# A change to a kernel

A Trainium2 kernel in raw Bass. Each change is traced through the code before it is run; then its result is given, and at the end why.

## The inputs

From the reference program:

~~~python
kernel_name = 'mk_gnn_ffn_d2_gnn_r16_0528b3'
~~~

The reference program's inputs, by name, type and shape:

~~~text
x: float32 [3125, 256]
src: int32 [50000]
dst: int32 [50000]
edge_type_16: int32 [50000]
edge_weight1: float32 [50000, 1]
L0_gnn_weight: float32 [16, 256, 256]
L0_ffn_gate_w: float32 [256, 16]
L0_ffn_gate_b: float32 [16]
L0_ffn_w1: float32 [16, 256, 512]
L0_ffn_w2: float32 [16, 256, 512]
L0_ffn_w3: float32 [16, 512, 256]
L1_gnn_W1: float32 [256, 256]
L1_gnn_a_src1: float32 [8, 32]
L1_gnn_a_dst1: float32 [8, 32]
L1_gnn_b1: float32 [256]
L1_gnn_W2: float32 [256, 256]
L1_gnn_a_src2: float32 [8, 32]
L1_gnn_a_dst2: float32 [8, 32]
L1_gnn_b2: float32 [256]
L1_ffn_sW1: float32 [256, 256]
L1_ffn_sb1: float32 [256]
L1_ffn_sW2: float32 [256, 128]
L1_ffn_sb2: float32 [128]
L1_ffn_sW3: float32 [128, 256]
L1_ffn_sb3: float32 [256]
L1_ffn_eW1: float32 [4, 256, 128]
L1_ffn_eb1: float32 [4, 128]
L1_ffn_eW2: float32 [4, 128, 64]
L1_ffn_eb2: float32 [4, 64]
L1_ffn_eW3: float32 [4, 64, 256]
L1_ffn_eb3: float32 [4, 256]
L1_ffn_gW: float32 [256, 4]
L1_ffn_gb: float32 [4]
~~~

## The kernel

This version passes the check below. Parts that the changes do not touch are left out, as marked.

~~~python
from contextlib import ExitStack
from itertools import islice
import concourse.bass as bass
from concourse import mybir
F32 = mybir.dt.float32
BF16 = mybir.dt.bfloat16
F32R = mybir.dt.float32r
I32 = mybir.dt.int32
U32 = mybir.dt.uint32
ALU = mybir.AluOpType
ACT = mybir.ActivationFunctionType
AX = mybir.AxisListType.X
P = 128
N = 3125
NT = 25
NP = NT * P
E = 50000
EW = 2 * P
ET = 196
S = 224
NS = NT + 1
SU = ET + NT
D = 256
R = 16
BIG = 1.0e30
CH = 8
CC = 2 * CH
NG4 = 4
NCH = S // CH
HW = 33
MSG = 8 * HW
ROW = MSG + 8
HID = 512
MT = (2 * NP + R * (P - 1)) // P
GT = 5
NGR = NT // GT
NG = 8
LAG = 7
GS = 4
# ... lines 40 to 45 stand in the diff
    def __init__(self, sem):
        self.sem = sem
        self.n = 0
    def put(self, ins):
        ins.then_inc(self.sem, 1)
        self.n += 1
        return self.n
# ... lines 53 to 60 left out
def build(nc, a, out):
    with ExitStack() as ctx:
        def sb(name, shape, dt=F32):
            return ctx.enter_context(nc.sbuf_tensor(name, shape, dt))
        def sem(name):
            return ctx.enter_context(nc.semaphore(name))
        def sems(name, n):
            return [sem(f"{name}{i}") for i in range(n)]
        def dram(name, shape, dt=F32):
            return nc.dram_tensor(name, shape, dt, kind="Internal").ap()
        vec, act, ten, pool, sync = nc.vector, nc.scalar, nc.tensor, nc.gpsimd, nc.sync
        PS = ctx.enter_context(nc.psum_tensor("banks", [P, 8, 512], F32))
        B = [PS[:, i, :] for i in range(8)]
        XS = dram("xs", [1 + NP, D])
        YS = dram("ys", [2 * KTH + MT * P, D])
        TR = dram("tr", [NP * R, D])
        HT = [dram(f"ht{i}", [NP, ROW]) for i in range(2)]
        names = ("src", "dst", "rel", "nrm")
        SE = {k: dram("se_" + k, [ET, EW], F32 if k == "nrm" else I32) for k in names}
        RD = dram("rd", [S, EW])
        DLD = dram("dld", [S, EW], BF16)
# ... lines 82 to 85 left out
        XT = sb("XT", [P, 2, NP])
        ident = sb("ident", [P, P])
        iorow = sb("iorow", [P, P])
        iocol = sb("iocol", [P, 1])
        iorowb = sb("iorowb", [P, P], BF16)
        onec = sb("onec", [P, 1])
        epsc = sb("epsc", [P, 1])
        ioi = sb("ioi", [P, P], I32)
        ioc = sb("ioc", [P, 1], I32)
        ios = sb("ios", [P, 4], I32)
        idx1T = sb("idx1T", [P, 512], I32)
        srcT = sb("srcT", [P, 512], I32)
        nrmT = sb("nrmT", [P, 512])
# ... lines 99 to 109 stand in the diff
            pass
        with nc.sbuf_tensor("below", [P, PARTS2_AT], F32):
            with nc.sbuf_tensor("parts2", [P, PARTS2], F32R) as parts2:
                pass
        arena = sb("arena", [P, ARENA])
        top = [0]
        def take(n, dt=F32):
            v = arena[:, top[0]:top[0] + n]
            top[0] += n
            assert top[0] <= ARENA, top[0]
            return v if dt == F32 else v.bitcast(dt)
# ... lines 121 to 126 left out
        dv, ac, pl = Own(sem("own_dve")), Own(sem("own_act")), Own(sem("own_pool"))
# ... lines 128 to 133 left out
        k_io, k_id, k_ok = sem("k_io"), sem("k_id"), sem("k_ok")
# ... lines 135 to 163 left out
        def dve_norm(L, before, keep=None, after=None):
            for g in range(NGR + 1):
# ... lines 166 to 181 left out
                for i in range((g - 1) * GT, g * GT):
                    if keep is None and i > 3:
                        vec.wait_ge(tp_ok, L + i - 3)
                    dst = xn[:, i % 4, :] if keep is None else keep[:, i, :]
# ... lines 186 to 197 left out
        def pe_norm(L, keep=None, then=None):
# ... lines 199 to 211 left out
        def act_norm(L, then=None):
# ... lines 213 to 240 left out
        flagf = take(2)
# ... lines 242 to 246 left out
        RW, RL = 125, 400
        ahead = [take(RL, dt=I32)[0:RW] for _ in range(2)]
        worse = take(RL)[0:RW]
        top[0] = base1
# ... lines 251 to 255 left out
        tf = take(2)
        ti = take(2, dt=I32)
        df = take(2)
        d128 = take(2)
        drow = take(EW)
        diag = take(2 * P).rearrange("p (g c) -> p g c", g=2)
# ... lines 262 to 268 stand in the diff
        tabs = [(i1, idx1T), (sf, srcT), (rows["nrm"], nrmT), (dl, dlT), (ne[:, :, 1:EW + 1], laT)]
        d_w, d_tr = sems("d_w", 4), sems("d_tr", 2)
        wh_ok, wl_ok = sem("wh_ok"), sem("wl_ok")
# ... lines 272 to 278 stand in the diff
        tr_rows = TR.rearrange("(n r) d -> n (r d)", r=R)
        def sp_weights():
# ... lines 281 to 285 left out
            sync.dma_start(ahead[0], a["dst"].rearrange("(p j) -> p j", j=RL)).then_inc(d_ch, 16)
            sync.dma_start(ahead[1][0:RW - 1, :], a["dst"][1:E - RL + 1].rearrange("(p j) -> p j", j=RL)).then_inc(d_ch, 16)
            sync.dma_start(ahead[1][RW - 1:RW, 0:RL - 1], a["dst"][E - RL + 1:E].rearrange("(p j) -> p j", p=1)).then_inc(d_ch, 16)
            sync.dma_start(ahead[1][RW - 1:RW, RL - 1:RL], a["dst"][E - 1:E].rearrange("(p j) -> p j", p=1)).then_inc(d_ch, 16)
        def act_weights():
            for g in range(4):
                q = slice(4 * g, 4 * g + 4)
                act.wait_ge(d_w[g], 32)
                act.copy(whi[:, :, q, :], wraw[:, :, q, :]).then_inc(wh_ok, 1)
# ... lines 295 to 326 left out
        def pe_rows(i):
            c = i % NX
            ten.wait_ge(xl_ok, i + 1)
            for j in range(8):
# ... lines 331 to 343 left out
                for n, (x, k, w) in enumerate(terms):
                    mm = ten.matmul(B[b][:, :], x[c][:, k, :], w[:, k, 2 * j:2 * j + 2, :].rearrange("p r d -> p (r d)"),
# ... lines 346 to 370 left out
        top[0] = base_sort
        VB = 3136
# ... lines 373 to 384 stand in the diff
            eng.load([reg], flagi[0:1, 0:1])
            with eng.If_ne(reg, 0):
                eng.wait_ge(d_tr[0], 64)
                eng.wait_ge(d_tr[1], 64)
                body()
        def pool_sort():
            for k in names:
                pool.dma_start(raw[k], inputs[k].rearrange("(p j) -> p j", j=RL)).then_inc(s_in, 16)
            pool.iota(Vi, [[1, VB]], base=0, channel_multiplier=0).then_inc(s_io, 1)
            pool.wait_ge(s_pos, 5)
            pool.wait_ge(d_cp, 192)
            for j in range(RL):
                pool.indirect_dma_start(REC, bass.IndirectOffsetOnAxis(ap=pi[:, j:j + 1], axis=0), recv["dst"][:, j, :],
                                        None).then_inc(s_rec, 16)
            pool.wait_ge(s_rec, 16 * RL)
            pool.dma_start(recv["dst"].rearrange("p j k -> p (j k)"),
                           REC.rearrange("(p j) k -> p (j k)", j=RL)).then_inc(s_back, 16)
            pool.wait_ge(s_raw, 4)
# ... lines 403 to 409 stand in the diff
                ten.wait_ge(s_hi, RL) if t == 0 else ten.wait_ge(s_wd, t)
                ten.matmul(B[6][:, 0:448], ones0, H[:, c:c + 448], start=True, stop=True)
                ten.matmul(B[7][:, 0:448], upper0, H[:, c:c + 448], start=True, stop=True).then_inc(s_mm, 1)
            ten.wait_ge(s_raw, 4)
        def dve_sort():
            own = Own(sem("sort_own"))
            def step(ins):
                vec.wait_ge(own.sem, own.put(ins))
            vec.wait_ge(s_in, 64)
            vec.wait_ge(s_io, 1)
            step(vec.memset(H, 0.0))
            step(vec.memset(carry, 0.0))
            step(vec.tensor_copy(Kf, raw["dst"]))
            step(vec.tensor_copy(V, Vi))
            for j in range(RL):
                vec.scalar_tensor_tensor(H[0:RW], V[0:RW], Kf[:, j:j + 1], H[0:RW], ALU.is_equal, ALU.add).then_inc(s_hi, 1)
# ... lines 426 to 441 left out
            for n, k in enumerate(names):
                vec.tensor_copy(recv[k][:, :, n], raw[k]).then_inc(s_pos, 1)
            vec.wait_ge(s_pos, 5)
            vec.wait_ge(s_back, 16)
            for n, k in enumerate(names):
                vec.tensor_copy(raw[k], recv[k][:, :, n]).then_inc(s_raw, 1)
        def pe_tables(i):
            if i == 2:
                ten.wait_ge(k_ok, WORSE)
                ten.matmul(B[7][0:1, 0:1], flagf[0:RW, 0:1], ones0[0:RW, 0:1], start=True, stop=True).then_inc(e_pe, 1)
            elif i == 3:
                unsorted(ten, pe_sort)
            elif i == 4:
                ten.wait_ge(k_ok, DIAG)
                for g in range(2):
                    ten.matmul(B[6][:, g * P:(g + 1) * P], ones0, diag[:, g, :], start=True, stop=True).then_inc(e_pe, 1)
# ... lines 458 to 463 stand in the diff
                    b = 6 + n % 2
                    if n == 0:
                        ten.wait_ge(q_ok, 9)
                    if n > 1:
                        ten.wait_ge(tb_ok, n - 1)
                    for g in range(4):
                        mm = ten.transpose(B[b][:, g * P:(g + 1) * P], src[:, g // 2, g % 2 * P:(g % 2 + 1) * P], ident[:, :])
                    mm.then_inc(e_pe, 1)
        def dve_tables(i):
            def step(ins):
                vec.wait_ge(dv.sem, dv.put(ins))
            if i == 2:
                vec.wait_ge(e_pe, 1)
                vec.tensor_copy(flagi[0:1, :], B[7][0:1, 0:1]).then_inc(k_ok, 1)
# ... lines 478 to 483 stand in the diff
                vec.wait_ge(d_rw, 32)
                step(vec.tensor_copy(ff, fi))
                step(vec.scalar_tensor_tensor(ff, sio, float(P), ff, ALU.mult, ALU.add))
                for g in range(2):
                    vec.tensor_scalar(diag[:, g, :], ident[:, :], ff[:, g:g + 1], None, ALU.mult).then_inc(k_ok, 1)
            elif i == 4:
                vec.wait_ge(e_pe, 3)
# ... lines 491 to 496 stand in the diff
                vec.tensor_scalar(df, df, float(NT), None, ALU.min).then_inc(k_ok, 1)
                vec.wait_ge(k_ok, SHIFT)
                dv.put(vec.tensor_scalar(d128, df, float(P), None, ALU.mult))
            elif i == 5:
                vec.wait_ge(e_pe, 5)
# ... lines 502 to 514 stand in the diff
                vec.tensor_copy(dlb, dl).then_inc(q_ok, 1)
                vec.tensor_tensor(ne[:, :, 1:EW], dl[:, :, 1:EW], dl[:, :, 0:EW - 1], ALU.not_equal).then_inc(q_ok, 1)
                vec.wait_ge(q_ok, 8)
                vec.tensor_scalar(rr, ne[:, :, 0:EW], -BIG, None, ALU.mult).then_inc(q_ok, 1)
            elif i == 7:
                for n, (src, dst) in enumerate(tabs):
                    vec.wait_ge(e_pe, 6 + n)
                    vec.tensor_copy(dst[:, :].rearrange("p (g s a) -> p g a s", g=2, a=2),
                                    B[6 + n % 2].rearrange("p (g a s) -> p g a s", g=2, a=2)).then_inc(tb_ok, 1)
        def pool_tables():
            unsorted(pool, pool_sort)
            pool.wait_ge(d_cp, 192)
# ... lines 527 to 534 stand in the diff
                                            bass.IndirectOffsetOnAxis(ap=ti[0:m, g:g + 1], axis=0)).then_inc(d_rw, 16)
        def sp_tables(i):
            if i == 7:
                sync.wait_ge(q_ok, 9)
                for src, dst in ((rr, RD), (dlb, DLD)):
                    sync.dma_start(dst[0:P, :], src[:, 0, :]).then_inc(d_dl, 16)
                    sync.dma_start(dst[P:S, :], src[0:S - P, 1, :]).then_inc(d_dl, 16)
# ... lines 542 to 556 left out
                dve_tables(i)
        def bank(eng, name):
# ... lines 559 to 607 stand in the diff
                    n = s % NG
                    if s >= NG:
                        vec.wait_ge(gm_ok, (s - NG) // GS + 1)
                    for h in range(2):
                        q = 2 * s + h
                        vec.tensor_scalar(OHr[:, n, h, :], iorow[:, :], dlT[:, q:q + 1], nrmT[:, q:q + 1], ALU.is_equal,
                                          ALU.mult).then_inc(oh_r, 1)
                if s >= LAG:
                    q = s - LAG
                    if q % CH == 0:
                        xo.load(q)
                    if q:
                        vec.wait_ge(ga_ok, q)
                    o = xf[:, bass.ds(xo.at(q), D)]
# ... lines 622 to 628 stand in the diff
        top[0] = LATER
        wx2 = [take(2 * 272).rearrange("p (k c) -> p k c", k=2) for _ in range(2)]
        bb2 = [take(D) for _ in range(2)]
        tad = take((NS + CH) * 8)
        raw_at = top[0]
# ... lines 634 to 649 left out
        top[0] = base0
# ... lines 651 to 668 left out
        both, sums, first = ([take(n * R) for n in (HALF, NT - HALF)] for _ in range(3))
# ... lines 670 to 687 left out
        top[0] = max(top[0], ix_at + NT * P + NT * 2 * MT)
# ... lines 689 to 705 left out
        def step(ins):
            vec.wait_ge(dv.sem, dv.put(ins))
# ... lines 708 to 726 left out
        def dve_route(b, t0, t1):
# ... lines 728 to 733 left out
            io = rows_of(iorow[:, 0:R], n)
# ... lines 735 to 829 left out
        def pe_routing():
            def logits(i):
# ... lines 832 to 835 left out
                for k in range(2):
                    mm = ten.matmul(B[b][:, n * R:(n + 1) * R], XT[:, k, i * P:(i + 1) * P], gw[:, k, :], start=(k == 0),
# ... lines 838 to 842 left out
            for b in range(2):
                mm = ten.matmul(B[4][:, 0:R], ones, last(b).rearrange("p r o -> p (r o)"), start=(b == 0), stop=(b == 1))
# ... lines 845 to 847 left out
            for k in range(2):
                ten.wait_ge(ix_ok, 2 * k + 2)
                for i in range(NT):
                    mm = ten.matmul(B[0][:, 0:2 * MT], ohp[:, k, i, :], ohj[:, k, i, :], start=(k == 0 and i == 0),
# ... lines 852 to 953 left out
        def pe_up(j):
# ... lines 955 to 957 left out
            for bank, W, done, used in ((c, W1, u1_ok, si_ok), (2 + c, W2, u2_ok, hd_ok)):
                if j > 1:
                    ten.wait_ge(used, j - 1)
                for h in range(4):
                    for k in range(2):
                        mm = ten.matmul(B[bank][:, h * P:(h + 1) * P], W[b][:, k, h * P:(h + 1) * P], xTt[c][:, k, :],
                                        start=(k == 0), stop=(k == 1))
                mm.then_inc(done, 1)
        def pe_down(j):
# ... lines 967 to 972 left out
            for n, (x, w, h) in enumerate(terms):
                mm = ten.matmul(B[4 + c][:, 0:D], x[c][:, h * P:(h + 1) * P], w[c][:, h, :], start=(n == 0), stop=(n == 11))
# ... lines 975 to 1030 left out
        def dve_combine(g):
            vec.wait_ge(d_cb[g % 2], 32 * (g // 2 + 1))
            for i in range(g * GT, g * GT + GT):
                y = YB[g % 2][:, :, i % GT, :]
                step(vec.scalar_tensor_tensor(X[:, i, :], y[:, 0], m8[:, i, 0:1], X[:, i, :], ALU.mult, ALU.add))
                vec.scalar_tensor_tensor(X[:, i, :], y[:, 1], m8[:, i, 1:2], X[:, i, :], ALU.mult, ALU.add).then_inc(cb_ok, 1)
# ... lines 1037 to 1043 stand in the diff
        acc3 = ACC.rearrange("p (n c) -> p n c", c=HW)
        NW_ = NS + CH
# ... lines 1046 to 1050 left out
        ft = take(NW_ * 8)
        TB = take(NW_ * 24, dt=BF16)
# ... lines 1053 to 1064 stand in the diff
        assert top[0] <= LATER, (top[0], LATER)
        O = [Gall[:, i * 5 * D:(i + 1) * 5 * D].rearrange("p (t c) -> p t c", c=D) for i in range(3)]
        O2 = [Gall[:, (3 + i) * 5 * D:(4 + i) * 5 * D].rearrange("p (t c) -> p t c", c=D) for i in range(3)]
        LOW = NT * R + NT * 8
        mo_ = Offsets(vec, rm, 8, (NS - 1) * 8)
# ... lines 1070 to 1085 stand in the diff
            return min(CH, SU - c * CH)
        def pe_project(L):
            def go(i):
# ... lines 1089 to 1093 left out
                for k in range(2):
                    mm = ten.matmul(B[b][:, 0:272], XT[:, k, i * P:(i + 1) * P], wx2[L][:, k, :], start=(k == 0), stop=(k == 1))
                mm.then_inc(pm_ok, 1)
            return go
        def act_project(L):
            def go(i):
# ... lines 1100 to 1103 left out
                if n:
                    act.wait_ge(d_ht[b], 16 * n)
                act.wait_ge(pm_ok, NT * L + i + 1)
                act.copy(hst[:, b, 0:MSG].rearrange("p (h c) -> p h c", c=HW)[:, :, 0:32],
                         B[b][:, 0:D].rearrange("p (h c) -> p h c", c=32)).then_inc(p2_ok, 1)
                act.copy(hst[:, b, MSG:ROW], B[b][:, D:D + 8]).then_inc(p2_ok, 1)
                act.copy(tad[:, i * 8:(i + 1) * 8], B[b][:, D + 8:D + 16]).then_inc(pj_ok, 1)
            return go
        def sp_project(L):
            for i in range(NT):
                sync.wait_ge(p2_ok, 2 * (NT * L + i + 1))
                sync.dma_start(HT[L][i * P:(i + 1) * P, :], hst[:, i % 4, :]).then_inc(d_ht[i % 4], 16)
# ... lines 1116 to 1149 stand in the diff
                    act.wait_ge(oh_ok, k - 1)
                    act.wait_ge(mx_ok, k - 1)
                for j in range(CC):
                    q = c * CC + j
# ... lines 1154 to 1156 left out
            def widen(c):
                b, k = c % 2, L * NCH + c
                act.wait_ge(ob_ok, k + 1)
                if c > 1:
                    act.wait_ge(half_ok, turn(L, c - 2))
                act.copy(OH[b], OHb[b]).then_inc(oh_ok, 1)
            masks(0)
            for i in range(-2, NCH):
                n, q = i + 1, i + 2
                if 0 <= q < NCH:
                    scores(q)
                if 0 <= n < NCH:
                    if n:
                        act.wait_ge(f_in, L * (NCH - 1) + n)
                        act.activation(fc, fc, ACT.Exp).then_inc(f_ok, 1)
# ... lines 1172 to 1187 stand in the diff
                ten.wait_ge(sp_ok, k + 1)
                ten.wait_ge(ot_ok, k + 1)
                if c:
# ... lines 1191 to 1197 stand in the diff
                b, k = c % 2, L * NCH + c
                ten.wait_ge(scan_ok, k + 1)
                for n in range(2):
                    t = ten.transpose(B[7][:, EW + n * 8 * CH:EW + (n + 1) * 8 * CH], SC[:, n * P:(n + 1) * P],
                                      ident[0:8 * CH, 0:8 * CH])
# ... lines 1203 to 1207 left out
                for j in range(CC):
                    n = 25 * (j // 2)
                    mm = ten.matmul(B[6][:, n:n + 25], OHb[b][:, j, :], SB[:, j, 0:25], start=(j % 2 == 0), stop=(j % 2 == 1))
                mm.then_inc(mx_ok, 1)
            def products(c, j0, j1):
                b, k = c % 2, L * NCH + c
                for j in range(j0, min(j1, steps_of(c))):
                    n, t = j % 4, SU * L + c * CH + j
                    ten.wait_ge(w_ok, CH * k + j + 1)
                    if j == 0:
# ... lines 1218 to 1225 stand in the diff
                c, n, q = i, i + 1, i + 2
                c_on, n_on, q_on = (0 <= k < NCH for k in (c, n, q))
                if q_on:
                    last = scores(q)
                if n_on:
                    to_.load(n * CH)
# ... lines 1232 to 1235 left out
                last.then_inc(half_ok, 1)
                if q_on:
                    maxima(q)
                if n_on:
                    products(n, 0, 4).then_inc(pr_ok, 1)
        def thirds(place, src, rest, last, n):
            def put(go, ready):
                ins = go()
                ins.wait_op(dv.sem, ready, "sem-ge")
                return ins
# ... lines 1246 to 1257 left out
        def dve_gat(L):
# ... lines 1259 to 1324 left out
            def values(c):
# ... lines 1326 to 1341 left out
                state["max"] = after_own(vec.tensor_copy(Mo, M[:, bass.ds(mo_.at(c * CH), 8)]), state["max"])
                yield
                for j in range(CH):
                    if j == 0:
                        vec.wait_ge(vv_ok, k + 1)
                    o = M[:, bass.ds(mo_.at(c * CH + j), 8)]
                    state["max"] = after_own(vec.tensor_tensor(o, o, VV[:, j, :], ALU.max), state["max"])
                    yield
            def weights_of(c):
# ... lines 1351 to 1357 stand in the diff
                for t in (16, 32):
                    vec.wait_ge(dv.sem, v)
# ... lines 1360 to 1368 left out
                vec.tensor_tensor(e4, e4, pe[:, :, :, 40:48], ALU.subtract).then_inc(ee_ok, 1)
                yield
                vec.wait_ge(ee_ok, k + 1)
                vec.tensor_scalar(EE, EE, 0.0, None, ALU.min).then_inc(x_in, 1)
# ... lines 1373 to 1384 stand in the diff
                if c:
                    vec.wait_ge(f_ok, L * (NCH - 1) + c)
                    vec.wait_ge(ad_ok, SU * L + c * CH)
                    o = ACC[:, bass.ds(ao_.at(c * CH), MSG)].rearrange("p (h c) -> p h c", c=HW)
                    f = fc.rearrange("p (h o) -> p h o", o=1).to_broadcast([P, 8, HW])
                    state["rescaled"] = dv.put(vec.tensor_tensor(o, o, f, ALU.mult))
            state["max"] = dv.put(vec.memset(M, -BIG))
            first = dv.put(vec.memset(lo_, 0.0))
            for _ in thirds(lambda t: TB3[:, :, 16 * t:16 * t + 8], heads_of(tad), heads_of(ft), dv.sem, first):
# ... lines 1394 to 1468 left out
        top[0] = base0
# ... lines 1470 to 1478 left out
        top[0] = PARTS2_AT
# ... lines 1480 to 1486 left out
        rel = [nrmT, dlT, laT, srcT[:, :].bitcast(F32)]
# ... lines 1488 to 1490 left out
        at = raw_at
# ... lines 1492 to 1553 left out
        def pe_last_norm():
            def logits(i):
                terms = [(x, k, w) for x, w in ((xhi3, 0), (xhi3, 1), (xlo3, 0)) for k in range(2)]
                for n, (x, k, w) in enumerate(terms):
                    mm = ten.matmul(B[0][:, i * 4:(i + 1) * 4], x[:, k, i * P:(i + 1) * P], gWp[w][:, k, :], start=(n == 0),
                                    stop=(n == 5))
                mm.then_inc(lg_ok, 1)
            for i in range(NT):
# ... lines 1562 to 1564 left out
                src = xn[:, i % 4, :]
# ... lines 1566 to 1571 left out
        def dve_gates():
# ... lines 1573 to 1583 left out
            io = iorow[:, 0:8].rearrange("p (o r) -> p o r", o=1).to_broadcast([P, NT, 8])
# ... lines 1585 to 1611 left out
        def pe_unit(tc, n):
# ... lines 1613 to 1615 left out
            if n == ROWS:
                if tc == 0:
                    ten.wait_ge(wg_ok, 1)
                for i in range(nn // P):
                    mm = ten.transpose(unit_bank(m)[0:8, i * P:(i + 1) * P], wts[:, tc * 4 + i, :], ident[:, :])
# ... lines 1621 to 1624 left out
            if n in PAIR:
                q = n - PAIR[0]
                ten.wait_ge(v_ok, UNITS * tc + ROWS + 1)
                for w, end in ((wTh, 0), (wTl, 1)):
                    mm = ten.matmul(B[(7, 0)[q]][:, 0:nn], sel[0:8, q].rearrange("p h c -> p (h c)"), w[tc % 2][0:8, 0:nn],
# ... lines 1630 to 1633 left out
            for j, ((wh, wl), (xh, xl)) in enumerate(parts_):
                ten.matmul(unit_bank(m)[:, 0:nn], wh, xh, start=(j == 0), stop=False)
                ten.matmul(unit_bank(m)[:, 0:nn], wh, xl, start=False, stop=False)
                mm = ten.matmul(unit_bank(m)[:, 0:nn], wl, xh, start=False, stop=(j == 1))
# ... lines 1638 to 1679 left out
        def pe_outputs(tc):
            ten.wait_ge(l_ok, lows(tc, PAIR[1]))
            for q in range(width(tc) // P):
# ... lines 1683 to 1689 left out
                for n, ((xh, xl), (wh, wl)) in enumerate(pairs):
                    ten.matmul(o, xh, wh, start=(n == 0), stop=False)
                    ten.matmul(o, xh, wl, start=False, stop=False)
                    mm = ten.matmul(o, xl, wh, start=False, stop=(n == 3))
# ... lines 1694 to 1864 left out
~~~

## The check

Each version is built for the chip and then run in the instruction-level simulator with its race detector on. The run must end, and the outputs must be finite and agree with the reference within bounds. A version can fail by a data race, a semaphore race, a deadlock, NaN or inf, wrong values, a read of memory that it has not written, or a refusal by the build. The simulator fills memory that was never written with NaN and refuses most reads of bytes that still belong to an earlier tile.

## Change 1, to the kernel above

~~~diff
--- before.py
+++ after.py
@@ -40,6 +40,9 @@
 NW = 3
 HALF = 15
 NX = 3
+RB = 40
+RG = 25
+GIVEN0 = (4 - RG) % 4
 KTH = 4096
 WHOLE = 12582912.0
 class Own:
@@ -99,11 +102,13 @@
         dlT = sb("dlT", [P, 512])
         laT = sb("laT", [P, 512])
         doff = {m: sb(f"doff{m}", [1, S], I32) for m in (8, 48, D, MSG)}
+        slot_r, slot_g, need = (sb(n, [1, S], I32) for n in ("slot_r", "slot_g", "need"))
+        given = sb("given", [1, 64], I32)
         bns = sb("bns", [P, 10, 6])
         mv = sb("mv", [P, NT, 2])
         rstd = sb("rstd", [P, NT])
         xn = sb("xn", [P, 4, D])
-        ARENA = 34344
+        ARENA = 34296
         PARTS = 2 * 2 * R * D + 2 * NX * 2 * P
         PARTS2_AT, PARTS2 = 12216, 16234
         with nc.sbuf_tensor("parts", [P, PARTS], F32R) as parts:
@@ -262,7 +267,10 @@
         junk = take(EW)
         def pair(n, dt=F32):
             return take(n, dt=dt).rearrange("p (g c) -> p g c", g=2)
-        rows = {k: pair(512, F32 if k == "nrm" else I32) for k in names}
+        by_step = ("dst", "nrm")
+        rows = {k: pair(512, F32 if k == "nrm" else I32) for k in by_step}
+        by_block = {k: pair(512, I32) for k in ("src", "rel")}
+        brow, bmod = take(S)[0:1], take(S)[0:1]
         i1, sf, dl = pair(512), pair(512), pair(512)
         dlb = pair(256, BF16)
         ne, rr = pair(2 * (EW + 1)), pair(512)
@@ -272,7 +280,7 @@
         d_cp, d_ch = sem("d_cp"), sem("d_ch")
         xl_ok, tm_ok, ev_ok = sem("xl_ok"), sem("tm_ok"), sem("ev_ok")
         e_pe, ti_ok, d_rw, d_dl = (sem(n) for n in ("e_pe", "ti_ok", "d_rw", "d_dl"))
-        tb_ok, q_ok = sem("tb_ok"), sem("q_ok")
+        tb_ok, q_ok, rb_ok, d_rb = sem("tb_ok"), sem("q_ok"), sem("rb_ok"), sem("d_rb")
         inputs = {"src": a["src"], "dst": a["dst"], "rel": a["edge_type_16"], "nrm": a["edge_weight1"].rearrange("e o -> (e o)")}
         full = (ET - 1) * EW
         rest = E - full
@@ -373,12 +381,12 @@
         V, H, cur, hits = (take(VB) for _ in range(4))
         Vi = hits.bitcast(I32)
         raw = {k: take(RL, dt=(F32 if k == "nrm" else I32))[0:RW] for k in names}
-        Kf, pf = take(RL)[0:RW], take(RL)[0:RW]
+        Kf, pf = (xn.rearrange("p a d -> p (a d)")[0:RW, i * RL:(i + 1) * RL] for i in range(2))
         pi = pf.bitcast(I32)
         carry = take(2)
         recv = {k: (H if k == "nrm" else H.bitcast(I32))[0:RW, 0:4 * RL].rearrange("p (j k) -> p j k", k=4) for k in names}
-        s_in, s_rec, s_back, s_se, s_io, s_hi, s_mm, s_pos, s_raw, s_wd = (sem("sort_" + n) for n in (
-            "in", "rec", "back", "se", "io", "hist", "mm", "pos", "raw", "used"))
+        s_in, s_rec, s_back, s_se, s_io, s_hi, s_mm, s_pos, s_raw, s_wd, s_end = (sem("sort_" + n) for n in (
+            "in", "rec", "back", "se", "io", "hist", "mm", "pos", "raw", "used", "end"))
         def unsorted(eng, body):
             eng.wait_ge(k_ok, FLAG)
             reg = eng.alloc_register("unsorted")
@@ -403,7 +411,8 @@
             for k in names:
                 pool.dma_start(SE[k].rearrange("t c -> (t c)")[0:E].rearrange("(p j) -> p j", j=RL), raw[k]).then_inc(s_se, 16)
             pool.wait_ge(s_se, 64)
-            pool.memset(flagf[:, 1:2], 0.0)
+            pool.memset(flagf[:, 1:2], 0.0).then_inc(s_end, 1)
+            pool.wait_ge(s_end, 1)
         def pe_sort():
             ten.wait_ge(k_id, UPPER)
             for t, c in enumerate(range(0, VB, 448)):
@@ -458,6 +467,8 @@
             elif i == 5:
                 ten.wait_ge(k_ok, SHIFT)
                 for g in range(2):
+                    ten.matmul(B[7][0:1, EW + g * P:EW + (g + 1) * P], tf[:, g:g + 1], ident[:, :], start=True, stop=True)
+                for g in range(2):
                     ten.matmul(B[7][0:1, g * P:(g + 1) * P], df[:, g:g + 1], ident[:, :], start=True, stop=True).then_inc(e_pe, 1)
             elif i == 7:
                 for n, (src, dst) in enumerate(tabs):
@@ -478,6 +489,8 @@
             elif i == 3:
                 unsorted(vec, dve_sort)
                 vec.memset(fi, 1000000).then_inc(k_ok, 1)
+                for k in by_block:
+                    vec.memset(by_block[k][:, 1, :], 0).then_inc(rb_ok, 1)
                 n0 = dv.put(vec.tensor_copy(sio, ios[:, 0:2]))
                 vec.wait_ge(dv.sem, n0)
                 n1 = dv.put(vec.tensor_scalar(thr, sio, float(P), float(P), ALU.mult, ALU.add))
@@ -491,6 +504,11 @@
                 for g in range(2):
                     step(vec.tensor_scalar(junk[:, 0:ET], B[6][:, 0:ET], thr[:, g:g + 1], None, ALU.is_lt, ALU.add,
                                            accum_out=cnt0[:, g:g + 1]))
+                n = (ET - GIVEN0 + 3) // 4
+                first = bmod[0:1, 0:n]
+                step(vec.tensor_scalar(first, B[6][0:1, GIVEN0:ET:4], 1.0 / P, 0.5 / P - 0.5, ALU.mult, ALU.add))
+                step(vec.tensor_scalar(first, first, WHOLE, None, ALU.add))
+                dv.put(vec.tensor_scalar(given[:, 0:n], first, -WHOLE, None, ALU.add))
                 step(vec.tensor_scalar(tf, cnt0, -1.0, 0.0, ALU.add, ALU.max))
                 vec.tensor_copy(ti, tf).then_inc(ti_ok, 1)
                 step(vec.tensor_tensor(df, sio, tf, ALU.subtract))
@@ -502,13 +520,26 @@
                 step(vec.tensor_copy(drow[0:1, :], B[7][0:1, 0:EW]))
                 for m in doff:
                     dv.put(vec.tensor_scalar(doff[m][:, :], drow[0:1, 0:S], float(m), None, ALU.mult))
-                for k in names:
+                for k in by_step:
                     vec.memset(rows[k][:, 1, :], 0.0 if k == "nrm" else 0).then_inc(ti_ok, 1)
                 vec.memset(ne[:, :, 0:1], 1.0).then_inc(q_ok, 1)
                 vec.memset(ne[:, :, EW:EW + 1], 1.0).then_inc(q_ok, 1)
-                vec.wait_ge(d_rw, 160)
-                vec.scalar_tensor_tensor(i1, rows["src"], float(R), rows["rel"], ALU.mult, ALU.add).then_inc(q_ok, 1)
-                vec.tensor_copy(sf, rows["src"]).then_inc(q_ok, 1)
+                step(vec.tensor_copy(brow, B[7][0:1, EW:EW + S]))
+                step(vec.tensor_scalar(bmod, brow, 1.0 / RG, 0.5 / RG - 0.5, ALU.mult, ALU.add))
+                step(vec.tensor_scalar(bmod, bmod, WHOLE, None, ALU.add))
+                step(vec.tensor_scalar(bmod, bmod, -WHOLE, None, ALU.add))
+                step(vec.scalar_tensor_tensor(bmod, bmod, -float(RG), brow, ALU.mult, ALU.add))
+                step(vec.tensor_scalar(slot_g[:, :], bmod, float(2 * ROW), None, ALU.mult))
+                step(vec.tensor_scalar(bmod, brow, 1.0 / RB, 0.5 / RB - 0.5, ALU.mult, ALU.add))
+                step(vec.tensor_scalar(bmod, bmod, WHOLE, None, ALU.add))
+                step(vec.tensor_scalar(bmod, bmod, -WHOLE, None, ALU.add))
+                step(vec.scalar_tensor_tensor(bmod, bmod, -float(RB), brow, ALU.mult, ALU.add))
+                dv.put(vec.tensor_scalar(slot_r[:, :], bmod, float(2 * D), None, ALU.mult))
+                dv.put(vec.tensor_scalar(need[:, :], brow, 1.0, None, ALU.add))
+                vec.wait_ge(d_rb, 64)
+                vec.scalar_tensor_tensor(i1, by_block["src"], float(R), by_block["rel"], ALU.mult, ALU.add).then_inc(q_ok, 1)
+                vec.tensor_copy(sf, by_block["src"]).then_inc(q_ok, 1)
+                vec.wait_ge(d_rw, 96)
                 for g in range(2):
                     vec.tensor_scalar(dl[:, g, :], rows["dst"][:, g, :], d128[:, g:g + 1], None, ALU.subtract).then_inc(q_ok, 1)
                 vec.wait_ge(q_ok, 6)
@@ -527,8 +558,12 @@
             pool.wait_ge(k_ok, FIRSTS)
             pool.dma_start(fi[:, 0:1], SE["dst"][0:P, 0:1], allow_slow_non_contiguous=True).then_inc(d_rw, 16)
             pool.dma_start(fi[0:ET - P, 1:2], SE["dst"][P:ET, 0:1], allow_slow_non_contiguous=True).then_inc(d_rw, 16)
-            pool.wait_ge(ti_ok, 5)
-            for k in names:
+            pool.wait_ge(rb_ok, 2)
+            for k in by_block:
+                pool.dma_start(by_block[k][:, 0, :], SE[k][0:P, :]).then_inc(d_rb, 16)
+                pool.dma_start(by_block[k][0:ET - P, 1, :], SE[k][P:ET, :]).then_inc(d_rb, 16)
+            pool.wait_ge(ti_ok, 3)
+            for k in by_step:
                 for g in range(2):
                     m = P if g == 0 else S - P
                     pool.indirect_dma_start(rows[k][0:m, g, :], None, SE[k],
@@ -559,49 +594,65 @@
             return [[eng.alloc_register(f"{name}{k}_{i}") for i in range(CH)] for k in range(2)]
         class Offsets:
             def __init__(self, eng, regs, mult, most):
-                self.eng, self.regs, self.mult, self.most = eng, regs, mult, most
+                self.eng, self.regs, self.most = eng, regs, most
+                self.table = doff[mult] if mult in doff else slot_g
             def load(self, s0):
-                self.eng.load(self.regs[(s0 // CH) % 2], doff[self.mult][0:1, s0:s0 + CH])
+                self.eng.load(self.regs[(s0 // CH) % 2], self.table[0:1, s0:s0 + CH])
             def at(self, s):
                 return self.eng.snap(self.regs[(s // CH) % 2][s % CH], min_val=0, max_val=self.most)
-        rv, rm, rt, rp = bank(vec, "rv"), bank(vec, "rm"), bank(vec, "rt"), bank(ten, "rp")
+        rv, rm, rt, rp, rw = bank(vec, "rv"), bank(vec, "rm"), bank(vec, "rt"), bank(ten, "rp"), bank(ten, "rw")
+        rg, ra = bank(vec, "rg"), bank(act, "ra")
         top[0] = base0
-        Gr = take(NG * 2 * D).rearrange("p (n a d) -> p n a d", n=NG, a=2)
         OHr = take(NG * 2 * P).rearrange("p (n a d) -> p n a d", n=NG, a=2)
-        top[0] = max(top[0], 16384)
-        zer = take(D)
+        Gr = take(RB * 2 * D)
+        zer = arena[:, 16384:16384 + D]
         xf = X[:, :, :].rearrange("p t d -> p (t d)")
         xo = Offsets(vec, rv, D, (NS - 1) * D)
         d_g = sems("d_g", NG)
         d_zg, oh_r, gm_ok, ga_ok = (sem(n) for n in ("d_zg", "oh_r", "gm_ok", "ga_ok"))
+        ld_ok = sem("ld_ok")
+        landed = ten.alloc_register("landed")
         def pool_gather():
             pool.wait_ge(tb_ok, 1)
             pool.wait_ge(tm_ok, 8 * NT)
             pool.wait_ge(d_tr[0], 32 * 13)
             pool.wait_ge(d_tr[1], 32 * 12)
-            for s in range(SU):
-                n = s % NG
-                if s >= NG:
-                    pool.wait_ge(gm_ok, (s - NG) // GS + 1)
+            for b in range(ET):
+                if b % 4 == 0 and b + 3 >= RB:
+                    pool.wait_ge(gm_ok, (b + 3 - RB + NT - 1) // GS + 1)
+                if b % 4 == 0 and b > 4:
+                    pool.wait_ge(ld_ok, b - 4)
                 for h in range(2):
-                    q = 2 * s + h
-                    pool.indirect_dma_start(Gr[:, n, h, :], None, TR,
-                                            bass.IndirectOffsetOnAxis(ap=idx1T[:, q:q + 1], axis=0)).then_inc(d_g[n], 16)
+                    q, o = 2 * b + h, (2 * (b % RB) + h) * D
+                    pool.indirect_dma_start(Gr[:, o:o + D], None, TR,
+                                            bass.IndirectOffsetOnAxis(ap=idx1T[:, q:q + 1], axis=0)).then_inc(d_g[b % NG], 16)
+        def sp_block(k, b):
+            before = k * (ET // NG + (b % NG < ET % NG))
+            sync.wait_ge(d_g[b % NG], 32 * (before + b // NG + 1))
+            sync.sem_inc(ld_ok, 1)
+        def sp_landed():
+            for b in range(ET):
+                sp_block(0, b)
         def pe_gather():
             ten.wait_ge(ev_ok, 8 * NT)
+            ten.wait_ge(tb_ok, 1)
             for s in range(SU):
-                n = s % NG
-                ten.wait_ge(d_g[n], 32 * (s // NG + 1))
+                n, k, i = s % NG, (s // CH) % 2, s % CH
+                if i == 0:
+                    ten.load(rp[k], slot_r[0:1, s:s + CH])
+                    ten.load(rw[k], need[0:1, s:s + CH])
+                ten.reg_alu(landed, rw[k][i], 1, ALU.max)
+                ten.wait_ge(ld_ok, landed)
                 ten.wait_ge(oh_r, 2 * s + 2)
                 if s >= NG:
                     ten.wait_ge(ga_ok, s - NG + 1)
-                ten.matmul(B[n][:, 0:D], OHr[:, n, 0, :], Gr[:, n, 0, :], start=True, stop=False)
-                mm = ten.matmul(B[n][:, 0:D], OHr[:, n, 1, :], Gr[:, n, 1, :], start=False, stop=True)
+                for h in range(2):
+                    o = ten.snap(rp[k][i], min_val=0, max_val=(RB - 1) * 2 * D)
+                    mm = ten.matmul(B[n][:, 0:D], OHr[:, n, h, :], Gr[:, h * D:][:, bass.ds(o, D)], start=(h == 0), stop=(h == 1))
                 if s % GS == GS - 1 or s == SU - 1:
                     mm.then_inc(gm_ok, 1)
         def dve_gather():
             vec.wait_ge(tm_ok, 8 * NT)
-            vec.memset(zer, 0.0).then_inc(k_ok, 1)
             vec.wait_ge(tb_ok, 4)
             for s in range(SU + LAG):
                 if s < SU:
@@ -622,7 +673,9 @@
                     ins = vec.tensor_tensor(o, o, B[q % NG][:, 0:D], ALU.add)
                     ins.wait_op(gm_ok, q // GS + 1, "sem-ge")
                     ins.then_inc(ga_ok, 1)
+            vec.memset(zer, 0.0).then_inc(k_ok, 1)
         def sp_gather():
+            sp_landed()
             sync.wait_ge(k_ok, ZEROS)
             sync.dma_start(XS[0:1, :], zer[0:1, :]).then_inc(d_zg, 16)
         LATER = ARENA - 5600
@@ -1037,7 +1090,7 @@
             vec.wait_ge(cb_ok, g * GT + GT)
         top[0] = base0
         rep = [idx1T[0:8 * CH, i * EW:(i + 1) * EW].bitcast(F32) for i in range(2)]
-        AS, SC = xn[:, 0, 0:P], xn[0:8 * CH, 1, :]
+        AS, SC = [xn[:, 0, i * P:(i + 1) * P] for i in range(2)], xn[0:8 * CH, 1, :]
         SM, EE, VV = (v.rearrange("p (s c) -> p s c", c=8) for v in (xn[:, 2, 0:P], xn[:, 3, 0:P], nrmT[:, 0:8 * CH]))
         EX = [nrmT[:, (1 + i) * P:(2 + i) * P].rearrange("p (s c) -> p s c", c=8) for i in range(2)]
         ACC = take(NS * MSG)
@@ -1053,12 +1106,12 @@
         TB3 = TB.rearrange("p (n c) -> p n c", c=48)
         tmid = take(CH * 8)
         O_AT = top[0]
-        Gall = take(NG4 * CC * ROW)
-        G = [Gall[:, i * CC * ROW:(i + 1) * CC * ROW].rearrange("p (s c) -> p s c", c=ROW) for i in range(NG4)]
+        Gall = take(RG * 2 * ROW + CH * 2 * MSG)
+        WG = Gall[:, RG * 2 * ROW:].rearrange("p (s a c) -> p s a c", s=CH, a=2)
         xtf = XT[:, :, :].rearrange("p k n -> p (k n)")
         OH = [xtf[:, i * CC * P:(i + 1) * CC * P].rearrange("p (s c) -> p s c", c=P) for i in range(2)]
         OT = [xtf[:, (4 + i) * CC * P // 2:(5 + i) * CC * P // 2].bitcast(BF16) for i in range(2)]
-        hst = G[3].rearrange("p s c -> p (s c)")[:, 0:4 * ROW].rearrange("p (b c) -> p b c", b=4)
+        hst = Gall[:, 24 * 2 * ROW:26 * 2 * ROW].rearrange("p (b c) -> p b c", b=4)
         SB = take(CC * 13, dt=BF16).rearrange("p (s c) -> p s c", c=26)
         OHb = [take(CC * P // 2, dt=BF16).rearrange("p (s c) -> p s c", c=P) for _ in range(2)]
         vp = take(CH)
@@ -1070,16 +1123,19 @@
         ao_ = Offsets(vec, rv, MSG, (NS - 1) * MSG)
         tb_ = Offsets(vec, rt, 48, (NS - 1) * 48)
         to_ = Offsets(ten, rp, 48, (NS - 1) * 48)
-        d_rep, d_ot, d_gat, d_ht = sems("d_rep", 2), sems("d_ot", 2), sems("d_gat", NG4), sems("d_ht", 4)
+        gv_, ga_ = (Offsets(e, regs, 2 * ROW, (RG - 1) * 2 * ROW) for e, regs in ((vec, rg), (act, ra)))
+        d_rep, d_ot, d_ht = sems("d_rep", 2), sems("d_ot", 2), sems("d_ht", 4)
+        have, more, more2, gone = *(act.alloc_register(n) for n in ("have", "more", "more2")), pool.alloc_register("gone")
+        room_ok = sem("room_ok")
+        past, firsts = pool.alloc_register("past"), [pool.alloc_register(f"first{i}") for i in range(16)]
         pm_ok, p2_ok, pj_ok, one_ok = (sem(n) for n in ("pm_ok", "p2_ok", "pj_ok", "one_ok"))
         as_ok, half_ok, scan_ok, back_ok, sm_ok, sb_ok, mx_ok, vv_ok, sp_ok, ee_ok, x_in, x_ok = (sem(n) for n in (
             "as_ok", "half_ok", "scan_ok", "back_ok", "sm_ok", "sb_ok", "mx_ok", "vv_ok", "sp_ok", "ee_ok", "x_in", "x_ok"))
         w_ok, f_in, f_ok, pr_ok, ad_ok, ob_ok, oh_ok, ot_ok = (sem(n) for n in (
             "w_ok", "f_in", "f_ok", "pr_ok", "ad_ok", "ob_ok", "oh_ok", "ot_ok"))
         nm_ok, el_in, el_ok, hd4_ok, at_ok = (sem(n) for n in ("nm_ok", "el_in", "el_ok", "hd4_ok", "at_ok"))
-        def rows_in(L, c):
-            per_layer = (7 * 256, 7 * 256, 7 * 256, 6 * 256 + 160)[c % NG4]
-            return d_gat[c % NG4], L * per_layer + c // NG4 * 256 + (160 if c == NCH - 1 else 256)
+        def block_at(at):
+            return Gall[:, bass.ds(at, 2 * ROW)].rearrange("p (a c) -> p a c", a=2)
         def turn(L, i):
             return L * (NCH + 2) + i + 3
         def steps_of(c):
@@ -1116,34 +1172,50 @@
         def pool_gat(L):
             for b in range(4):
                 pool.wait_ge(d_ht[b], 16 * (L + 1) * (7, 6, 6, 6)[b])
-            for c in range(NCH):
-                for j in range(2 * steps_of(c)):
-                    if c >= NG4 and j == 0:
-                        pool.wait_ge(pr_ok, L * NCH + c - NG4 + 1)
-                    if c >= NG4 and j == 8:
-                        pool.wait_ge(half_ok, turn(L, c - NG4))
-                    q = c * CC + j
-                    pool.indirect_dma_start(G[c % NG4][:, j, :], None, HT[L],
-                                            bass.IndirectOffsetOnAxis(ap=srcT[:, q:q + 1], axis=0)).then_inc(d_gat[c % NG4], 16)
+            for b in range(ET):
+                if b % 4 == 0 and b > 4:
+                    pool.wait_ge(ld_ok, ET * (L + 1) + b - 4)
+                if b % 4 == 0 and b + 3 >= RG:
+                    n = (b + 4 - RG) // 4
+                    if n % 16 == 0 or b < RG:
+                        pool.load(firsts[n % 16:], given[0:1, n:n - n % 16 + 16])
+                    pool.reg_alu(gone, firsts[n % 16], 1, ALU.max)
+                    pool.reg_alu(past, gone, L * NCH * CH, ALU.add)
+                    pool.wait_ge(w_ok, past)
+                    pool.sem_inc(room_ok, 1)
+                for h in range(2):
+                    q, o = 2 * b + h, (2 * (b % RG) + h) * ROW
+                    pool.indirect_dma_start(Gall[:, o:o + ROW], None, HT[L],
+                                            bass.IndirectOffsetOnAxis(ap=srcT[:, q:q + 1], axis=0)).then_inc(d_g[b % NG], 16)
+        def ends_and_places(eng, L, c):
+            b, k = c % 2, L * NCH + c
+            if c > 1:
+                eng.wait_ge(scan_ok, k - 1)
+            eng.dma_start(rep[b], RD[c * CH:(c + 1) * CH, :].rearrange("s (o c) -> s o c", o=1)
+                          .to_broadcast([CH, 8, EW])).then_inc(d_rep[b], 16)
+            if c > 1:
+                eng.wait_ge(half_ok, turn(L, c - 3))
+            eng.dma_start(OT[b], DLD[c * CH:(c + 1) * CH, :].rearrange("s c -> (s c)").rearrange("(o n) -> o n", o=1)
+                          .to_broadcast([P, CC * P])).then_inc(d_ot[b], 16)
         def sp_gat(L):
-            for c in range(NCH):
-                b, k = c % 2, L * NCH + c
-                if c > 1:
-                    sync.wait_ge(scan_ok, k - 1)
-                sync.dma_start(rep[b], RD[c * CH:(c + 1) * CH, :].rearrange("s (o c) -> s o c", o=1)
-                               .to_broadcast([CH, 8, EW])).then_inc(d_rep[b], 16)
-                if c > 1:
-                    sync.wait_ge(half_ok, turn(L, c - 3))
-                sync.dma_start(OT[b], DLD[c * CH:(c + 1) * CH, :].rearrange("s c -> (s c)").rearrange("(o n) -> o n", o=1)
-                               .to_broadcast([P, CC * P])).then_inc(d_ot[b], 16)
+            ends_and_places(sync, L, 0)
+            ends_and_places(sync, L, 1)
+            for b in range(ET):
+                sp_block(L + 1, b)
         def act_gat(L):
             def scores(c):
                 k = L * NCH + c
-                act.wait_ge(*rows_in(L, c))
-                if c:
-                    act.wait_ge(half_ok, turn(L, c - 3))
-                act.copy(AS.rearrange("p (a s h) -> p s a h", a=2, h=8),
-                         G[c % NG4][:, :, MSG:ROW].rearrange("p (s a) h -> p s a h", a=2)).then_inc(as_ok, 1)
+                ga_.load(c * CH)
+                act.load([have], need[0:1, c * CH + CH - 1:c * CH + CH])
+                act.reg_alu(more, have, 1, ALU.max)
+                act.reg_alu(more2, more, ET * (L + 1), ALU.add)
+                act.wait_ge(ld_ok, more2)
+                if c > 1:
+                    act.wait_ge(half_ok, turn(L, c - 4))
+                    act.wait_ge(ee_ok, k - 1)
+                for j in range(CH):
+                    act.copy(AS[c % 2].rearrange("p (a s h) -> p s a h", a=2, h=8)[:, j],
+                             block_at(ga_.at(c * CH + j))[:, :, MSG:ROW]).then_inc(as_ok, 1)
             def masks(c):
                 b, k = c % 2, L * NCH + c
                 if c > 1:
@@ -1172,16 +1244,18 @@
                     widen(n)
                     act.wait_ge(x_in, L * NCH + n + 1)
                     act.activation(EX[n % 2], EE, ACT.Exp).then_inc(x_ok, 1)
+                    if n + 2 < NCH:
+                        ends_and_places(act, L, n + 2)
                 if q + 1 < NCH and q >= 0:
                     masks(q + 1)
         def pe_gat(L):
             def scores(c):
                 k = L * NCH + c
-                ten.wait_ge(as_ok, k + 1)
+                ten.wait_ge(as_ok, CH * (k + 1))
                 if c:
                     ten.wait_ge(sm_ok, k)
                 for n in range(2):
-                    t = ten.transpose(B[7][0:8 * CH, n * P:(n + 1) * P], AS[:, n * 8 * CH:(n + 1) * 8 * CH], ident[:, :])
+                    t = ten.transpose(B[7][0:8 * CH, n * P:(n + 1) * P], AS[c % 2][:, n * 8 * CH:(n + 1) * 8 * CH], ident[:, :])
                 return t
             def expand(c):
                 b, k = c % 2, L * NCH + c
@@ -1191,7 +1265,7 @@
                     ten.wait_ge(ee_ok, k)
                 for j in range(CC):
                     t = TB[:, bass.ds(to_.at(c * CH + j // 2), 48)]
-                    mm = ten.matmul(B[4 + j // 8][:, 48 * (j % 8):48 * (j % 8) + 48], OT[b][:, j * P:(j + 1) * P], t,
+                    mm = ten.matmul(B[4 + j % 2][:, 48 * (j // 2):48 * (j // 2) + 48], OT[b][:, j * P:(j + 1) * P], t,
                                     start=True, stop=True)
                 return mm
             def maxima(c):
@@ -1218,8 +1292,8 @@
                         ten.wait_ge(oh_ok, k + 1)
                     if c * CH + j > 3:
                         ten.wait_ge(ad_ok, t - 3)
-                    ten.matmul(B[n][:, 0:MSG], OH[b][:, 2 * j, :], G[c % NG4][:, 2 * j, 0:MSG], start=True, stop=False)
-                    mm = ten.matmul(B[n][:, 0:MSG], OH[b][:, 2 * j + 1, :], G[c % NG4][:, 2 * j + 1, 0:MSG], start=False,
+                    ten.matmul(B[n][:, 0:MSG], OH[b][:, 2 * j, :], WG[:, j, 0, :], start=True, stop=False)
+                    mm = ten.matmul(B[n][:, 0:MSG], OH[b][:, 2 * j + 1, :], WG[:, j, 1, :], start=False,
                                     stop=True)
                 return mm
             for i in range(-2, NCH):
@@ -1351,7 +1425,7 @@
                 k = L * NCH + c
                 pe = PS[:, 4:6, 0:384].rearrange("p b (s c) -> p b s c", c=48)
                 e4 = EE.rearrange("p (b s) c -> p b s c", b=2)
-                g4 = G[c % NG4][:, :, MSG:ROW].rearrange("p (b s) c -> p b s c", b=2)
+                g4 = AS[c % 2].rearrange("p (b s c) -> p b s c", b=2, c=8)
                 vec.wait_ge(half_ok, turn(L, c - 1))
                 v = dv.put(vec.tensor_tensor(e4, pe[:, :, :, 0:8], g4, ALU.add))
                 yield
@@ -1373,12 +1447,13 @@
                 yield
             def weigh(c):
                 k = L * NCH + c
-                g = G[c % NG4]
+                gv_.load(c * CH)
                 vec.wait_ge(x_ok, k + 1)
-                for j in range(0, CC, 2):
-                    gm = g[:, j:j + 2, 0:MSG].rearrange("p s (h c) -> p s h c", c=HW)
-                    ex = EX[c % 2][:, j:j + 2, :].rearrange("p s (h o) -> p s h o", o=1).to_broadcast([P, 2, 8, HW])
-                    vec.tensor_tensor(gm, gm, ex, ALU.mult).then_inc(w_ok, 1)
+                for j in range(CH):
+                    gm = block_at(gv_.at(c * CH + j))[:, :, 0:MSG].rearrange("p a (h c) -> p a h c", c=HW)
+                    ex = EX[c % 2].rearrange("p (a s) h -> p a s h", a=2)[:, :, j, :].rearrange("p a (h o) -> p a h o", o=1)
+                    vec.tensor_tensor(WG[:, j].rearrange("p a (h c) -> p a h c", c=HW), gm, ex.to_broadcast([P, 2, 8, HW]),
+                                      ALU.mult).then_inc(w_ok, 1)
                     yield
             def open_sums(c):
                 ao_.load(c * CH)
~~~

### Trace

1. Hunks in order.
- RB=40, RG=25 and GIVEN0 appear.
- slot_r, slot_g, need (224 each) and given (64) are added; ARENA loses 48.
- src and rel rows go by block (by_block), dst and nrm by step; brow and bmod are taken.
- rb_ok, d_rb and s_end are added; Kf and pf move to xn.
- PE transposes tf into B[7] columns 256..511.
- given is computed from B[6]; slot tables come from brow.
- Pool loads by_block directly.
- Gr becomes a ring of 40 blocks, with ld_ok fed by SP.
- zer's memset moves to the end.
- AS is doubled; Gall becomes a 25-block ring plus WG; hst moves.
- ends_and_places is split between SP and ACT.
- B[4]/B[5] are indexed by half (j%2).
- weigh writes WG.

2. Space. Four new tensors cost 3·896+256 = 2944 B and the arena gives back 192, so growth is 2752 B. Printed tensors now: XT 6400, small constants 456, five tables 2560, doff 896, new 736, bns/mv/rstd 135, xn 1024, arena 34296. That is 46503 words, or 186012 B. The usable size is about 212992 B. X and lines 82 to 85 are not printed, so the total cannot be formed. If X is 26·256 words outside the arena, 53159 of 53248 words are used. That is tight but inside before padding. Gall grows by 416 words: 25·544+8·528 = 17824 against 17408. The assert against LATER has unprinted takes.

3. Table counts. ti_ok: ti 1 + two memsets = 3, as waited. d_rw: fi 32 + 2·2·16 = 96. d_rb: 4·16 = 64. rb_ok: 2. q_ok: 2+2+2 = 6, unchanged. e_pe gains nothing from the tf matmuls, and 1+2+2 = 5 still holds. Those matmuls precede the df matmuls, and TensorE matmuls complete in program order, so e_pe 5 covers brow's read. A second start clears bits and not data in B[7], so the tf values survive.

4. Do the floors hold? For x = 128q+r, x/128+0.5/128-0.5 rounds to q. For 25 and 40 the margins are 0.5/25 and 0.5/40, well above fp32 error near 200. given holds (196-3+3)//4 = 49 entries, and B[6][3:196:4] has 49. Pool's last load takes entries 32..47. All are written.

5. tf is the last block j with tile(first_j)+j ≤ s, so a block j that has another after it ends at step ≤ j+24. In the first gather, b=40 writes over blocks 0..3, last step 27, and waits gm_ok ≥ (43-40+24)//4+1 = 7, i.e. steps 0..27. At b=192 the wait is 179//4+1 = 45, steps 0..179, and block 155 ends at 179. Steps up to b-13 need only blocks up to b-13, which are already issued, so no cycle forms.

6. Can d_g be met by another block's increments? Blocks b and b+8 share one. At b=8 Pool waits ld_ok ≥ 4, so blocks 0..3 landed before 8..11 go out; at b=192, 188 landed. Across passes, SP consumed blocks 188..195 before its projection stores, and Pool waits d_ht. `before` is 25k for n<4 and 24k otherwise; 196 = 8·24+4 agrees. ld_ok has SP as its only incrementer, after each wait.

7. PE waits ld_ok ≥ need, i.e. block+1, on slot_r and need. Both are written with dv.put and no wait. pe_gather's added wait on tb_ok 1 follows later DVE instructions; the Trainium skill states the VectorE queue is strict FIFO, so they are complete. The last slot reaches 39·512+512 = 20480, Gr's size.

8. zer lies inside Gr. The memset now follows the last add, which waited gm_ok 56, so every PE read is done and every landed block is consumed. SP stores after ZEROS.

9. Gall ring: b=24 writes slots 24,0,1,2, hence needs blocks 0..2 finished. n=0 gives the start step of block 3, and w_ok ≥ that many steps. b=28 gives n=1, block 7 = 28-21. b=192 gives n=42, block 171. w_ok grows by 8 per chunk for 28 chunks, matching L·224. ACT's copies precede its exp, and DVE waits x_ok, so they are covered as well.

10. Does Pool's wait on w_ok close a cycle? Weighing step s in chunk n needs scores up to chunk n+1, at most step s+15. Block(s)=b-22, so at most block b-7. Those are issued and SP posts them in order. No cycle.

11. WG has eight slots, so does weigh(c) overwrite products(c-1)? weights_of(c) waits half_ok turn(L,c-1), PE iteration c-1. The products(c,4,8) call is unprinted, but the removed Pool wait `half_ok, turn(L, c - NG4)` guarded exactly rows 8..15 of the old buffer, i.e. steps 4..7. The chain half_ok, x_in, x_ok then orders WG's writes.

12. AS[c%2]: turn(L,c-4) is PE iteration c-4, which ran scores(c-2); ee_ok ≥ k-1 covers DVE's read for chunk c-2. as_ok counts 8 per chunk, as PE waits. Whether unprinted code uses xn[:,0,128:256] is not shown. Layouts: AS, EE and EX go (half, step); the PSUM write at B[4+j%2], column 48·(j//2), agrees, and ex picks [a][j].

13. ACT's ends_and_places(n+2): scan_ok ≥ k-1 is chunk n's scan; half_ok turn(L,n-1) was already implied by x_in. OT for n was last read by expand(n) in that iteration. masks(n+2) comes after. RD and DLD readiness reaches ACT through d_rep and scan_ok. No hang.

14. hst covers slot 24 and 544 words of WG. Pool waits for all d_ht before gathering. Layer 1's projection follows layer 0's last products.

15. Sort: Kf and pf in xn, 800 of 1024 words; other use of xn at that time is unprinted. DVE allocates a fourth bank of 16 registers; the limit is not stated by the Trainium skill.

16. Weighing: no certain fault stands. The riskiest new access is Pool's reuse of Gall slots by given, closed by `pool.wait_ge(w_ok, past)`. Residual doubt lies in space, DVE registers and unprinted xn use. The forecast is a pass.

Verdict before the run: it passes the check (chance of passing: 75 in 100).

### Result

The version passed the check. It also gave the right result on a Trainium2 chip.

## Why change 1 passed

A near version deadlocked:

~~~text
DeadlockException: Deadlock detected!
simulate(): machine quiescent with 12 timeline(s) still parked — deadlock:
  Core 0: DVE waits for SP, SP waits for PL, PL waits for DVE.
  The program has branches, so an instruction said to be still to come may never run.
  Core 0: DVE is stuck at I-54266 (TensorScalarPtr, kernel.py:1388): d_ot0 (Sem206) is 176 and must be >= 192. SP I-2674 (DMACopy, kernel.py:1197) would add 16, but comes 5 instructions after I-2664, where SP is stuck; 16 more instructions would add to it.
[cut]
~~~

From that version to this one (the hunks that bear on the fault; 2 others are left out):

~~~diff
--- before.py
+++ after.py
@@ -1180,23 +1183,24 @@
                     pool.reg_alu(past, gone, L * NCH * CH, ALU.add)
                     pool.wait_ge(w_ok, past)
-                if b % 4 == 0 and b > 4:
-                    pool.wait_ge(ld_ok, ET * (L + 1) + b - 4)
+                    pool.sem_inc(room_ok, 1)
                 for h in range(2):
                     q, o = 2 * b + h, (2 * (b % RG) + h) * ROW
                     pool.indirect_dma_start(Gall[:, o:o + ROW], None, HT[L],
                                             bass.IndirectOffsetOnAxis(ap=srcT[:, q:q + 1], axis=0)).then_inc(d_g[b % NG], 16)
+        def ends_and_places(eng, L, c):
+            b, k = c % 2, L * NCH + c
+            if c > 1:
+                eng.wait_ge(scan_ok, k - 1)
+            eng.dma_start(rep[b], RD[c * CH:(c + 1) * CH, :].rearrange("s (o c) -> s o c", o=1)
+                          .to_broadcast([CH, 8, EW])).then_inc(d_rep[b], 16)
+            if c > 1:
+                eng.wait_ge(half_ok, turn(L, c - 3))
+            eng.dma_start(OT[b], DLD[c * CH:(c + 1) * CH, :].rearrange("s c -> (s c)").rearrange("(o n) -> o n", o=1)
+                          .to_broadcast([P, CC * P])).then_inc(d_ot[b], 16)
         def sp_gat(L):
-            for c in range(NCH):
-                b, k = c % 2, L * NCH + c
-                if c > 1:
-                    sync.wait_ge(scan_ok, k - 1)
-                sync.dma_start(rep[b], RD[c * CH:(c + 1) * CH, :].rearrange("s (o c) -> s o c", o=1)
-                               .to_broadcast([CH, 8, EW])).then_inc(d_rep[b], 16)
-                if c > 1:
-                    sync.wait_ge(half_ok, turn(L, c - 3))
-                sync.dma_start(OT[b], DLD[c * CH:(c + 1) * CH, :].rearrange("s c -> (s c)").rearrange("(o n) -> o n", o=1)
-                               .to_broadcast([P, CC * P])).then_inc(d_ot[b], 16)
-                for n in range(c * CH, min((c + 1) * CH, ET)):
-                    sp_block(L + 1, n)
+            ends_and_places(sync, L, 0)
+            ends_and_places(sync, L, 1)
+            for b in range(ET):
+                sp_block(L + 1, b)
         def act_gat(L):
             def scores(c):
@@ -1241,4 +1245,6 @@
                     act.wait_ge(x_in, L * NCH + n + 1)
                     act.activation(EX[n % 2], EE, ACT.Exp).then_inc(x_ok, 1)
+                    if n + 2 < NCH:
+                        ends_and_places(act, L, n + 2)
                 if q + 1 < NCH and q >= 0:
                     masks(q + 1)
~~~

The easiest place to break is the ring of loops between Pool, SP, ACT and DVE. Pool issues a group of four blocks only after `pool.wait_ge(w_ok, past)`, which DVE's weighing raises, and SP posts `ld_ok` block by block in order. A chunk's `rep` and `OT` loads must therefore not queue behind blocks that still need that weighing.

Here SP issues only chunks 0 and 1, both before its block loop. ACT issues the rest with `ends_and_places(act, L, n + 2)`, right after chunk n's exp.

The near version put both jobs in one SP loop: chunk c+1's loads stood behind `sp_block` for blocks up to 8c+7. Its message has `d_ot0` at 176, needing 192. If that is layer 0, it is the twelfth even load, chunk 22, behind blocks 168..175.

Likely SP stood at block 172. With each wait folded into the next instruction, 173, 174, 175, rep and OT make the five instructions. Pool at b=172 waits for block 151's start step, at most 151+24 = 175, so it can need weighing in chunk 21. DVE, one chunk ahead, waited for chunk 22's `OT`. That matches DVE on SP, SP on Pool, Pool on DVE.

The deciding rule comes from code and message: each queue stops at its first unmet wait.

The trace in hindsight. Step 10 came nearest to deciding it: block b-22 with scores up to s+15 gives at most block b-7, already issued. It follows only the scores, however. Step 13 supplies the other half, the loads on ACT, and ends "No hang" without asking what would happen if they stood behind SP's block loop, which is the real risk. Step 16 names ring reuse under `past` as riskiest; that is the wait on Pool's side of the cycle, but not the line that differs.

The result settles the doubts of steps 2 and 12 and the register doubt of step 15 for this version: space, the other use of `xn[:,0,128:256]`, and the fourth bank of registers. Steps 2, 11, 12, 13 and 15 leaned in part on left-out lines.

To carry over. When a queue that reports landed blocks in order also issues loads for a consumer, check that no load stands behind a block whose slot is freed only by that consumer's progress past that load.
